# A change to a kernel

A Trainium2 kernel in raw Bass. Each change is traced through the code before it is run; then its result is given, and at the end why.

## The inputs

From the reference program:

~~~python
kernel_name = 'mk_vit_tower_d1_tok_img1024_r4_f1b3a9'
~~~

The reference program's inputs, by name, type and shape:

~~~text
x: float32 [32, 3, 96, 96]
L0_tok_W: float32 [256, 768]
L0_tok_b: float32 [256]
L0_tok_class_token: float32 [1, 1, 256]
L0_tok_pos_embedding: float32 [1, 37, 256]
L0_attn_ln1_w: float32 [256]
L0_attn_ln1_b: float32 [256]
L0_attn_q_w: float32 [256, 256]
L0_attn_q_b: float32 [256]
L0_attn_k_w: float32 [256, 256]
L0_attn_k_b: float32 [256]
L0_attn_v_w: float32 [256, 256]
L0_attn_v_b: float32 [256]
L0_attn_o_w: float32 [256, 256]
L0_attn_o_b: float32 [256]
L0_attn_ln2_w: float32 [256]
L0_attn_ln2_b: float32 [256]
L0_attn_fc_w: float32 [1024, 256]
L0_attn_fc_b: float32 [1024]
L0_attn_proj_w: float32 [256, 1024]
L0_attn_proj_b: float32 [256]
L0_ffn_gate_w: float32 [16, 256]
L0_ffn_Wg: float32 [16, 1024, 256]
L0_ffn_Wu: float32 [16, 1024, 256]
L0_ffn_Wd: float32 [16, 256, 1024]
L0_ffn_Sg: float32 [512, 256]
L0_ffn_Su: float32 [512, 256]
L0_ffn_Sd: float32 [256, 512]
~~~

## The kernel

This version passes the check below. Parts that the changes do not touch are left out, as marked.

~~~python
from contextlib import ExitStack
import numpy as np
import concourse.bass as bass
from concourse import mybir
P = 128
IMAGES, GRID, PATCH_K = 32, 36, 768
SEQ = GRID + 1
T = IMAGES * SEQ
TILES = -(-T // P)
TP = TILES * P
D = 256
# ... lines 12 to 18 stand in the diff
C = int(T * 2.0 / E)
HC = C // 2
SH = 512
SC = SH // P
ROW = D + E
BASE = SEQ + 2
BITS = 30
NOWHERE = 4096.0
PAIRS = MC // 2
WGU = 2 * KC * MLP
# ... lines 29 to 32 left out
K_ID, K_TRI = 0, P
K_CHUNK = 2 * P
K_PART = K_CHUNK + TILES * E
K_LIM = K_PART + TILES * E
K_IOTA = K_LIM + TILES * E
KCOLS = K_IOTA + HC
# ... lines 39 to 44 left out
AX = mybir.AxisListType.X
class Step:
    def __init__(self, i, c):
        self.i, self.c, self.par = i, c, c % 2
# ... lines 49 to 54 left out
    def off(self, k):
        return Step(self.i, self.c + k)
    def times(self, per, plus):
        return self.i * (2 * per) + (self.c * per + plus)
def vit_tower(nc, patches, sel, wtok, base, wqkv, bqkv, wo, bo, wfc, wproj, bproj, cols, gate,
              wsh, wsd, wex, consts, out):
    with ExitStack() as ctx:
        def sb(name, shape, dt=F32):
            return ctx.enter_context(nc.sbuf_tensor(name, shape, dt))
        def sem(name):
            return ctx.enter_context(nc.semaphore(name))
# ... lines 66 to 72 stand in the diff
        kst = sb("kst", [P, KCOLS])
        ident = kst[:, K_ID:K_ID + P]
# ... lines 75 to 89 left out
        wsh_s = sb("wsh_s", [P, KC, 2 * SH])
        wsd_s = sb("wsd_s", [P, SC, D])
# ... lines 92 to 94 left out
        h_all = sb("h_all", [P, TILES, D])
# ... lines 96 to 106 left out
        attnT = sb("attnT", [P, KC, P])
        hidT = sb("hidT", [P, MC, P])
# ... lines 109 to 119 stand in the diff
        mx = sb("mx", [P, TILES])
        score = sb("score", [P, TILES, E])
        sums = sb("sums", [P, TILES])
        cand = sb("cand", [P, E], I32)
        flip = sb("flip", [P, E], I32)
        cmp = sb("cmp", [P, TILES, E], BF16)
        ge = sb("ge", [P, TILES, 2, E], BF16)
        gef = sb("gef", [P, 2, TILES, E])
# ... lines 128 to 136 stand in the diff
        o_init = [sb(f"o_init{b}", [P, D]) for b in range(2)]
        slot_g = [sb(f"slot_g{b}_{k}", [HC, 1], U32) for b in range(2) for k in range(2)]
# ... lines 139 to 152 left out
        w_in = {n: sem(f"in_{n}") for n in ("consts", "tok", "qkv", "o", "fc", "proj", "moe")}
# ... lines 154 to 158 left out
        init_out = [sem(f"init_out{b}") for b in range(2)]
        ones_made, casts_made = sem("ones_made"), sem("casts_made")
        tok_done, h_copied = sem("tok_done"), sem("h_copied")
        a_stats, a_rstd, x0_made, xh_made = sem("a_stats"), sem("a_rstd"), sem("x0_made"), sem("xh_made")
# ... lines 163 to 168 stand in the diff
        fc_done, hid_made = sem("fc_done"), sem("hid_made")
        proj_done, hx_made, h2_made = sem("proj_done"), sem("hx_made"), sem("h2_made")
        f_stats, f_rstd, y_made = sem("f_stats"), sem("f_rstd"), sem("y_made")
        y_turned, yT_made = sem("y_turned"), sem("yT_made")
        v_passed, p_passed = sem("v_passed"), sem("p_passed")
        v_chain, p_chain = sem("v_chain"), sem("p_chain")
        logits_done, centred, exps_made, scores_made = sem("logits_done"), sem("centred"), sem("exps_made"), sem("scores_made")
        cmp_made, counted = sem("cmp_made"), sem("counted")
        split_made, prefixed = sem("split_made"), sem("prefixed")
        digits_made, hot_made, slots_done, slots_made = sem("digits_made"), sem("hot_made"), sem("slots_done"), sem("slots_made")
        sgu_done, sgel_made, shid_made = sem("sgu_done"), sem("sgel_made"), sem("shid_made")
        sd_done, init_made = sem("sd_done"), sem("init_made")
        slot_copied = sem("slot_copied")
        row_in = [sem(f"row_in{b}") for b in range(2)]
        x_turned, xgT_made = sem("x_turned"), sem("xgT_made")
        egu_done, egel_made, ehid_made = sem("egu_done"), sem("egel_made"), sem("ehid_made")
# ... lines 185 to 192 stand in the diff
                sp.dma_start(patch_s[s.par][:], patches[s.n]).then_inc(patch_in[s.par], 16)
                sp.dma_start(sel_s[s.par][:], sel[s.n]).then_inc(patch_in[s.par], 16)
            load_patch(Step(0, 0))
            sp.dma_start(wtok_s[:], wtok).then_inc(w_in["tok"], 16)
# ... lines 197 to 203 left out
            def load_gu(s, e):
                sp.dma_start(wex_s[s.par][:, 0:WGU], wex[e, :, 0:WGU]).then_inc(gu_in[s.par], 16)
            def load_dn(s, e):
                sp.dma_start(wex_s[s.par][:, WGU:WEX], wex[e, :, WGU:WEX]).then_inc(dn_in[s.par], 16)
# ... lines 208 to 232 stand in the diff
                sp.wait_ge(init_made, t + 1)
                sp.dma_start(out[t * P:(t + 1) * P, :], o_init[t % 2][:]).then_inc(init_out[t % 2], 16)
            with sp.Fori(0, E // 2 - 1) as i:
                for u in range(2):
# ... lines 237 to 239 left out
                    sp.wait_ge(down_done, s.times(1, 1))
                    load_dn(s, s.n + 2)
        @block.gpsimd
        def _(gp):
# ... lines 244 to 252 stand in the diff
                gp.tensor_scalar(tmp[:, k:k + 1], var, EPS, None, ALU.add).then_inc(p_chain, 1)
                gp.wait_ge(p_chain, base_count(1))
                return gp.tensor_tensor(rstd[:, k:k + 1], tmp[:, k:k + 1], nhalf[:], ALU.pow)
            def norm_c(s, at):
                gp.wait_ge(c_stats, s.times(1, 1))
# ... lines 258 to 263 stand in the diff
                gp.wait_ge(p_chain, at(3))
                gp.tensor_tensor(tmp[:, 5:6], tmp[:, 4:5], mv[:, 0, 1:2], ALU.mult).then_inc(p_chain, 1)
                gp.wait_ge(p_chain, at(4))
                inverse_root(3, tmp[:, 5:6], lambda k: at(4 + k)).then_inc(a_rstd, 1)
            def norm_f(s, at):
                gp.wait_ge(f_stats, s.times(1, 1))
                inverse_root(2, mv[:, 2, 1:2], at).then_inc(f_rstd, 1)
            def sum_hx(s):
# ... lines 272 to 292 stand in the diff
                norm_f(s, lambda k: count + 1 + k)
                count += 2
# ... lines 295 to 328 left out
        def _(act):
# ... lines 330 to 333 left out
            def copy_h(s):
                act.wait_ge(tok_done, s.times(1, 1))
                act.activation(h_all[:, s.n, :], ps_tok[:, 0:D], ACT.Copy).then_inc(h_copied, 1)
            def scale_xh(s):
                act.wait_ge(x0_made, s.times(1, 1))
                act.activation(xh[s.par][:], x_all[:, s.n, :], ACT.Copy, scale=rstd[:, 3:4]).then_inc(xh_made, 1)
# ... lines 340 to 344 left out
            def turn_xn(s):
                act.wait_ge(xh_turned, s.times(1, 1))
                affine(xnT, COL_LN1W, COL_LN1B).then_inc(xnT_made, 1)
            def qkv(s):
# ... lines 349 to 355 stand in the diff
            def turn_attn(s):
                act.wait_ge(attn_turned, s.times(1, 1))
                act.activation(attnT[:].rearrange("p k t -> p (k t)"), ps_tr[:, 0:D], ACT.Copy).then_inc(attnT_made, 1)
            def turn_x2(s):
                act.wait_ge(x2_turned, s.times(1, 1))
                affine(x2T, COL_LN2W, COL_LN2B).then_inc(x2T_made, 1)
            def gelu(s):
                for g in range(2):
                    act.wait_ge(fc_done, s.times(2, g + 1))
                    for k in range(4):
                        m = 4 * g + k
                        last = act.activation(hidT[:, m, :], ps_fc[g][:, k * P:(k + 1) * P], ACT.Gelu,
                                              bias=colc[:, COL_FCB + m:COL_FCB + m + 1])
                    last.then_inc(hid_made, 1)
            def turn_y(s):
                act.wait_ge(y_turned, s.times(1, 1))
                act.activation(yT[:, :, bass.ds(s.n * P, P)], ps_tr[:, 0:D].rearrange("p (k t) -> p k t", k=KC),
                               ACT.Copy).then_inc(yT_made, 1)
# ... lines 374 to 409 stand in the diff
                               ACT.Copy).then_inc(xgT_made, 1)
# ... lines 411 to 418 left out
            def expert(s, first, last):
# ... lines 420 to 435 left out
        def _(ve):
            ve.wait_ge(w_in["consts"], 32)
            ve.tensor_copy(tri_b[:], kst[:, K_TRI:K_TRI + P]).then_inc(casts_made, 1)
            def moments(k, src, at, done):
                ve.sem_inc(v_passed, 1)
                ve.bn_stats(stats[:, k, :], src).then_inc(v_chain, 1)
# ... lines 442 to 471 stand in the diff
            def a_scale(s):
                ve.wait_ge(a_rstd, s.times(1, 1))
                ve.wait_ge(a_stats, s.times(1, 1))
                ve.tensor_scalar(x_all[:, s.n, :], h_all[:, s.n, :], mv[:, 0, 0:1], rstd[:, 0:1],
                                 ALU.subtract, ALU.mult).then_inc(x0_made, 1)
# ... lines 477 to 492 left out
            def f_scale(s, has_older):
                ve.wait_ge(f_rstd, s.times(1, 1))
                ve.wait_ge(f_stats, s.times(1, 1))
                if has_older:
                    ve.wait_ge(y_out[s.par], s.half * 16)
                ve.tensor_scalar(y_s[s.par][:], h_all[:, s.n, :], mv[:, 2, 0:1], rstd[:, 2:3],
                                 ALU.subtract, ALU.mult).then_inc(y_made, 1)
# ... lines 500 to 581 stand in the diff
                chain += 1
                ins.then_inc(v_chain, 1)
                ve.wait_ge(v_chain, chain)
# ... lines 585 to 591 left out
            link(ve.tensor_tensor(score[:], score[:], sums[:].unsqueeze(2).to_broadcast([P, TILES, E]), ALU.mult))
            lim = kst[:, K_LIM:K_LIM + TILES * E].rearrange("p (t e) -> p t e", e=E)
# ... lines 594 to 620 stand in the diff
                ve.tensor_tensor(gef[:, k, :, :], score[:], tb, op)
            ve.wait_ge(prefixed, 1)
            pf = ps_prefix[:, 0:TILES * 2 * E].rearrange("p (t k e) -> p t k e", k=2, e=E)
            link(ve.tensor_copy(cgt[:], ps_count[:, 0:E]))
            link(ve.tensor_tensor(pos[:], pf[:, :, 1, :], cgt[:].unsqueeze(1).to_broadcast([P, TILES, E]), ALU.add))
# ... lines 626 to 632 left out
            for k, col in enumerate((K_CHUNK, K_PART)):
                v = kst[:, col:col + TILES * E].rearrange("p (t e) -> p t e", e=E)
                for b in range(2):
# ... lines 636 to 659 stand in the diff
                ve.wait_ge(egel_made, s.times(PAIRS, p + 1))
                ve.tensor_tensor(hexT[:, 2 * p:2 * p + 2, :].rearrange("p m c -> p (m c)"),
                                 ps_up[p % 2][:, 0:2 * C], gel[p % 2], ALU.mult).then_inc(ehid_made, 1)
# ... lines 663 to 668 left out
            def weigh(s):
# ... lines 670 to 674 left out
                ve.wait_ge(weight_made, s.times(2, 2))
# ... lines 676 to 692 stand in the diff
                expert(Step(i, 3), False, False)
                expert(Step(i, 4), False, False)
# ... lines 695 to 699 left out
        def _(pe):
# ... lines 701 to 704 left out
            def embed(s):
                pe.wait_ge(patch_in[s.par], s.half * 32 + 32)
                if not (isinstance(s.n, int) and s.n == 0):
                    pe.wait_ge(h_copied, s.times(1, 0))
                pe.matmul(ps_tok[:, 0:D], sel_s[s.par][:], base_s[:], start=True, stop=False)
                for k in range(TKC):
                    last = pe.matmul(ps_tok[:, 0:D], patch_s[s.par][:, k, :], wtok_s[:, k, :], start=False, stop=(k == TKC - 1))
                last.then_inc(tok_done, 1)
# ... lines 713 to 746 left out
            def project_mlp(s):
# ... lines 748 to 754 left out
                last.then_inc(proj_done, 1)
# ... lines 756 to 824 stand in the diff
            g = ge[:].rearrange("p t k e -> p (t k e)")
            pe.matmul(ps_prefix[:, 0:TILES * n], tri_b[:], g, start=True, stop=False)
            for t in range(TILES - 1):
                left = TILES - 1 - t
                pe.matmul(ps_prefix[:, (t + 1) * n:TILES * n].rearrange("p (t c) -> p t c", c=n), ones_b[:],
                          g[:, t * n:(t + 1) * n].unsqueeze(1).to_broadcast([P, left, n]),
                          start=False, stop=(t == TILES - 2))
# ... lines 832 to 850 stand in the diff
                pe.wait_ge(row_in[s.par], s.half * 32 + 32)
# ... lines 852 to 856 left out
            def gate_up(s, p):
# ... lines 858 to 862 left out
                for w, dst in ((0, ps_gate), (KC * MLP, ps_up)):
                    for x in range(2):
                        m = 2 * p + x
                        for k in range(KC):
                            lo = w + k * MLP + m * P
# ... lines 868 to 870 left out
            def down(s, p):
# ... lines 872 to 874 left out
                for m in (2 * p, 2 * p + 1):
                    for k in range(KC):
                        lo = WGU + m * D + k * P
# ... lines 878 to 881 left out
            def turn_eo(s):
                pe.wait_ge(eoT_made, s.times(1, 1))
                if not (isinstance(s.n, int) and s.n == 0):
                    pe.wait_ge(eo_made, s.times(2, 0))
                for b in range(2):
# ... lines 887 to 910 stand in the diff
            expert(Step(0, E - 1), False, True)
            down(Step(0, E - 1), PAIRS - 1)
            turn_eo(Step(0, E - 1))
def _lay_out(inp):
# ... lines 915 to 925 left out
    a["sel"] = np.ascontiguousarray(sel.reshape(BASE, TILES, P).transpose(1, 0, 2))
# ... lines 927 to 933 stand in the diff
    a["wo"], a["bo"] = chunks(f["L0_attn_o_w"]), f["L0_attn_o_b"][None]
# ... lines 935 to 968 left out
~~~

## The check

Each version is built for the chip and then run in the instruction-level simulator with its race detector on. The run must end, and the outputs must be finite and agree with the reference within bounds. A version can fail by a data race, a semaphore race, a deadlock, NaN or inf, wrong values, a read of memory that it has not written, or a refusal by the build. The simulator fills memory that was never written with NaN and refuses most reads of bytes that still belong to an earlier tile.

## Change 1, to the kernel above

~~~diff
--- before.py
+++ after.py
@@ -12,7 +12,7 @@
 KC = D // P
 TKC = PATCH_K // P
 H, HD = 16, 16
-HE = HD + 1
+HH = H // 2
 MLP = 1024
 MC = MLP // P
 E = 16
@@ -66,7 +66,10 @@
         bank = [ctx.enter_context(nc.psum_tensor(f"bank{n}", [P, 512], F32)) for n in range(8)]
         ps_tok, ps_tr, ps_qk, ps_v, ps_o = bank[0], bank[1], bank[2], bank[3], bank[4]
         ps_fc, ps_proj = (bank[5], bank[6]), bank[7]
-        ps_logit, ps_count, ps_prefix, ps_slot = bank[0], bank[1], bank[0], bank[1]
+        ps_num = bank[0][:, D:D + HH * HD]
+        ps_logit, ps_count, ps_prefix, ps_slot = bank[0], bank[1], bank[0], bank[1][:, E:5 * E]
+        ps_shared = (bank[2], bank[3], bank[5], bank[6])
+        ps_sd = [bank[b][:, h * D:(h + 1) * D] for b in (4, 7, 5, 6) for h in range(2)]
         ps_gate, ps_up, ps_down = (bank[2], bank[5]), (bank[3], bank[6]), (bank[4], bank[7])
         ps_xt, ps_ot = bank[0], bank[1]
         rows = nc.dram_tensor("token_rows", (TP, ROW), F32).ap()
@@ -109,11 +112,12 @@
         neg = sb("neg", [P, 2 * D])
         expo = sb("expo", [P, 2 * D])
         qk = [sb(f"qk{b}", [P, 2 * D]) for b in range(2)]
-        vx = [sb(f"vx{b}", [P, HE, H]) for b in range(2)]
+        vx = [sb(f"vx{b}", [P, HD, H]) for b in range(2)]
         scratch = sb("scratch", [P, SC * TP])
-        prod = scratch[:, 0:HD * HE * H]
-        kv = sb("kv", [P, HE, HD])
-        num = sb("num", [P, H, HE])
+        prod = [scratch[:, g * HH * D:(g + 1) * HH * D] for g in range(2)]
+        qkt = sb("qkt", [P, H, H])
+        num = sb("num", [P, HH, HD])
+        den = sb("den", [P, H])
         rden = sb("rden", [P, H])
         attn = sb("attn", [P, D])
         yT = sb("yT", [P, KC, TP])
@@ -128,9 +132,10 @@
         pos = sb("pos", [P, TILES, E])
         pos2 = sb("pos2", [P, TILES, E])
         cgt = sb("cgt", [P, E])
-        onehot = sb("onehot", [P, TILES, E // 4, HC], BF16)
+        onehot = [sb(f"onehot{b}", [P, TILES, 2, HC], BF16) for b in range(2)]
         digits = sb("digits", [P, TILES, E, 4], BF16)
         slotf = sb("slotf", [HC, E, 4])
+        warm = sb("warm", [1, 1])
         slot = sb("slot", [HC, E, 2], U32)
         gel_sh = sb("gel_sh", [P, 512])
         hshT = scratch[:].rearrange("p (m t) -> p m t", m=SC)
@@ -163,6 +168,7 @@
         xh_turned, xnT_made = sem("xh_turned"), sem("xnT_made")
         qkv_done, neg_made, exp_made, v_made = sem("qkv_done"), sem("neg_made"), sem("exp_made"), sem("v_made")
         qk_made, attn_made = sem("qk_made"), sem("attn_made")
+        prod_made, num_done = sem("prod_made"), sem("num_done")
         attn_turned, attnT_made, o_done = sem("attn_turned"), sem("attnT_made"), sem("o_done")
         x1_made, c_stats, c_rstd, x2_made = sem("x1_made"), sem("c_stats"), sem("c_rstd"), sem("x2_made")
         x2_turned, x2T_made = sem("x2_turned"), sem("x2T_made")
@@ -185,8 +191,13 @@
         down_done, eoT_made, e_turned, eo_made = sem("down_done"), sem("eoT_made"), sem("e_turned"), sem("eo_made")
         scattered, weight_made = sem("scattered"), sem("weight_made")
         block = ctx.enter_context(nc.Block())
-        SPAN = [(0, 512), (512, 512), (1024, 256)]
-        SHARED = [(lo, n, m) for lo, n in SPAN for m in range(SC)]
+        SPAN = 2 * P
+        SHARED = [(lo, m) for lo in range(0, TP, SPAN) for m in range(SC)]
+        EARLY = 3
+        FILL = [4 * (len(SHARED) - EARLY) * r // BITS for r in range(BITS + 1)]
+        HIDE = {r: [j for j in range(EARLY, len(SHARED))
+                    if min(q for q in range(BITS) if FILL[q + 1] >= 4 * (j - EARLY + 1)) + 2 == r]
+                for r in range(BITS + 2)}
         @block.sync
         def _(sp):
             def load_patch(s):
@@ -208,25 +219,25 @@
             def store_y(s):
                 sp.wait_ge(y_made, s.times(1, 1))
                 sp.dma_start(rows[bass.ds(s.n * P, P), 0:D], y_s[s.par][:]).then_inc(y_out[s.par], 16)
-            def turn(s, first, last):
-                if not last:
-                    sp.wait_ge(tok_done, s.times(1, 1))
-                    load_patch(s.off(2))
-                if not first:
-                    store_y(s.off(-1))
-            turn(Step(0, 0), True, False)
+            def next_patch(s):
+                sp.wait_ge(tok_done, s.times(1, -1))
+                load_patch(s)
+            next_patch(Step(0, 2))
             sp.dma_start(gate_s[:], gate).then_inc(w_in["moe"], 16)
             sp.dma_start(wsh_s[:], wsh).then_inc(w_in["moe"], 16)
             sp.dma_start(wsd_s[:], wsd).then_inc(w_in["moe"], 16)
-            turn(Step(0, 1), False, False)
+            next_patch(Step(0, 3))
+            next_patch(Step(0, 4))
             for e in range(2):
                 load_gu(Step(0, e), e)
                 load_dn(Step(0, e), e)
-            with sp.Fori(0, 3) as i:
-                turn(Step(i, 2), False, False)
-                turn(Step(i, 3), False, False)
-            for c in range(TILES - 2, TILES + 1):
-                turn(Step(0, c), False, True)
+            with sp.Fori(0, 2) as i:
+                for c in (1, 2):
+                    next_patch(Step(i, c + 4))
+                    store_y(Step(i, c - 1))
+            next_patch(Step(0, TILES - 1))
+            for t in range(4, TILES):
+                store_y(Step(0, t))
             sp.wait_ge(scores_made, 1)
             sp.dma_start(rows[:, D:ROW].rearrange("(t p) e -> p t e", p=P), score[:]).then_inc(score_out, 16)
             for t in range(TILES):
@@ -244,9 +255,7 @@
             gp.memset(ones_row[:], 1.0)
             gp.memset(nhalf[:], -0.5)
             gp.memset(ones_b[:], 1.0)
-            for b in range(2):
-                last = gp.memset(vx[b][:], 1.0)
-            last.then_inc(ones_made, 1)
+            gp.memset(warm[:], 0.0).then_inc(ones_made, 1)
             gp.wait_ge(ones_made, 1)
             def inverse_root(k, var, base_count):
                 gp.sem_inc(p_passed, 1)
@@ -258,6 +267,7 @@
                 inverse_root(1, mv[:, 1, 1:2], at).then_inc(c_rstd, 1)
             def norm_a(s, at):
                 gp.wait_ge(a_stats, s.times(1, 1))
+                gp.wait_ge(xh_made, s.times(1, 0))
                 inverse_root(0, mv[:, 0, 1:2], at).then_inc(p_chain, 1)
                 gp.wait_ge(p_chain, at(2))
                 gp.tensor_tensor(tmp[:, 4:5], rstd[:, 0:1], rstd[:, 0:1], ALU.mult).then_inc(p_chain, 1)
@@ -272,21 +282,20 @@
                 gp.wait_ge(x1_made, s.times(1, 1))
                 gp.wait_ge(h2_made, s.times(1, 0))
                 gp.tensor_tensor(hx[:], h_all[:, s.n, :], x_all[:, s.n, :], ALU.add).then_inc(hx_made, 1)
-            norm_a(Step(0, 0), lambda k: k)
-            def turn(s, first):
-                at = lambda k: s.times(7, 3 + k)
-                if not first:
-                    norm_c(s.off(-1), at)
-                    sum_hx(s.off(-1))
-                norm_a(s.off(1), (lambda k: at(1 + k)) if not first else (lambda k: 5 + k))
-                if not first:
-                    norm_f(s.off(-1), lambda k: at(6 + k))
-            turn(Step(0, 0), True)
-            with gp.Fori(0, (TILES - 2) // 2) as i:
-                turn(Step(i, 1), False)
-                turn(Step(i, 2), False)
-            count = 3 + 7 * (TILES - 1)
-            for c in (TILES - 1, TILES):
+            for t in range(3):
+                norm_a(Step(0, t), lambda k, t=t: 5 * t + k)
+            def turn(s):
+                at = lambda k: s.times(7, 8 + k)
+                norm_c(s.off(-1), at)
+                sum_hx(s.off(-1))
+                norm_a(s.off(2), lambda k: at(1 + k))
+                norm_f(s.off(-1), lambda k: at(6 + k))
+            with gp.Fori(0, 3) as i:
+                turn(Step(i, 1))
+                turn(Step(i, 2))
+            turn(Step(0, 7))
+            count = 8 + 7 * 8
+            for c in (TILES - 2, TILES - 1, TILES):
                 s = Step(0, c - 1)
                 norm_c(s, lambda k: count + k)
                 sum_hx(s)
@@ -349,7 +358,7 @@
                 act.wait_ge(qkv_done, s.times(1, 1))
                 act.wait_ge(qk_made, s.times(1, 0))
                 act.activation(neg[:], ps_qk[:], ACT.Relu, scale=-1.0).then_inc(neg_made, 1)
-                act.activation(vx[s.par][:, 0:HD, :].rearrange("p e h -> p (e h)"), ps_v[:, 0:D],
+                act.activation(vx[s.par][:].rearrange("p e h -> p (e h)"), ps_v[:, 0:D],
                                ACT.Copy).then_inc(v_made, 1)
                 act.wait_ge(neg_made, s.times(1, 1))
                 act.activation(expo[:], neg[:], ACT.Exp, scale=-1.0).then_inc(exp_made, 1)
@@ -374,36 +383,52 @@
             act.wait_ge(w_in["consts"], 32)
             copy_h(Step(0, 0))
             scale_xh(Step(0, 0))
+            copy_h(Step(0, 1))
             turn_xn(Step(0, 0))
             act.wait_ge(ones_made, 1)
             qkv(Step(0, 0))
-            def turn(s, first, last):
-                if not first:
+            scale_xh(Step(0, 1))
+            def turn(s, prev, nxt, third):
+                if prev:
                     turn_attn(s.off(-1))
-                if not last:
-                    copy_h(s.off(1))
-                if not first:
+                if nxt:
+                    turn_xn(s.off(1))
+                    qkv(s.off(1))
+                if third:
+                    copy_h(s.off(2))
+                if prev:
                     turn_x2(s.off(-1))
                     gelu(s.off(-1))
-                if not last:
-                    scale_xh(s.off(1))
-                    turn_xn(s.off(1))
-                    qkv(s.off(1))
-                if not first:
+                if third:
+                    scale_xh(s.off(2))
+                if prev:
                     turn_y(s.off(-1))
-            turn(Step(0, 0), True, False)
-            with act.Fori(0, (TILES - 2) // 2) as i:
-                turn(Step(i, 1), False, False)
-                turn(Step(i, 2), False, False)
-            turn(Step(0, TILES - 1), False, True)
-            turn(Step(0, TILES), False, True)
+            def gelu_shared(j):
+                act.wait_ge(sgu_done, j + 1)
+                if j >= 2:
+                    act.wait_ge(shid_made, j - 1)
+                act.activation(gel_sh[:, (j % 2) * SPAN:(j % 2 + 1) * SPAN], ps_shared[j % 4][:, 0:SPAN],
+                               ACT.Gelu).then_inc(sgel_made, 1)
+            turn(Step(0, 0), False, True, True)
+            with act.Fori(0, 3) as i:
+                turn(Step(i, 1), True, True, True)
+                turn(Step(i, 2), True, True, True)
+            turn(Step(0, 7), True, True, True)
+            turn(Step(0, 8), True, True, False)
+            turn(Step(0, 9), True, False, False)
+            s9 = Step(0, TILES - 1)
+            turn_attn(s9)
+            gelu_shared(0)
+            gelu_shared(1)
+            turn_x2(s9)
+            gelu(s9)
+            gelu_shared(2)
+            act.activation(warm[:], warm[:], ACT.Exp)
+            turn_y(s9)
             act.wait_ge(centred, 1)
             act.activation(score[:], score[:], ACT.Exp).then_inc(exps_made, 1)
-            for j, (lo, n, m) in enumerate(SHARED):
-                act.wait_ge(sgu_done, j + 1)
-                if j:
-                    act.wait_ge(shid_made, j)
-                act.activation(gel_sh[:, 0:n], ps_gate[j % 2][:, 0:n], ACT.Gelu).then_inc(sgel_made, 1)
+            for j in range(EARLY, len(SHARED)):
+                gelu_shared(j)
             def turn_x(s):
                 act.wait_ge(x_turned, s.times(1, 1))
                 act.activation(xgT[s.par].rearrange("p k c -> p (k c)"), ps_xt[:, 0:KC * C],
@@ -442,30 +467,33 @@
                 ve.wait_ge(v_chain, at(1))
                 ve.sem_inc(v_passed, 1)
                 ve.bn_aggr(mv[:, k, :], stats[:, k, :]).then_inc(done, 1)
-            def half_kv_product(s, g, at):
-                if g == 0:
-                    ve.wait_ge(v_made, s.times(1, 1))
-                n = HD // 2
-                k = qk[s.par][:, D:2 * D].rearrange("p (d h) -> p d h", h=H)[:, g * n:(g + 1) * n]
-                ve.tensor_tensor(prod4[:, g * n:(g + 1) * n], k.unsqueeze(2).to_broadcast([P, n, HE, H]),
-                                 vx[s.par][:].unsqueeze(1).to_broadcast([P, n, HE, H]), ALU.mult).then_inc(v_chain, 1)
-            def half_kv_sum(s, g, at):
-                n = HD // 2
+            def heads(ap, g):
+                return ap.rearrange("p (h d) -> p h d", d=HD)[:, g * HH:(g + 1) * HH]
+            def qk_product(s, g):
+                q = heads(qk[s.par][:, 0:D], g).unsqueeze(2).to_broadcast([P, HH, H, HD])
+                k = qk[s.par][:, D:2 * D].rearrange("p (j d) -> p j d", d=HD).unsqueeze(1).to_broadcast([P, HH, H, HD])
+                ve.tensor_tensor(prod[g].rearrange("p (h j d) -> p h j d", h=HH, j=H), q, k, ALU.mult).then_inc(v_chain, 1)
+            def qk_sum(s, g, at):
                 ve.wait_ge(v_chain, at)
-                ve.tensor_reduce(kv[:].rearrange("p e d -> p d e")[:, g * n:(g + 1) * n], prod4[:, g * n:(g + 1) * n],
+                ve.tensor_reduce(qkt[:, g * HH:(g + 1) * HH, :], prod[g].rearrange("p (h j d) -> p h j d", h=HH, j=H),
                                  AX, ALU.add).then_inc(v_chain, 1)
-            def half_out_product(s, g, at):
-                n = H // 2
+            def v_product_pe(s, at):
+                ve.wait_ge(v_made, s.times(1, 1))
                 ve.wait_ge(v_chain, at)
-                q = qk[s.par][:, 0:D].rearrange("p (h d) -> p h d", d=HD)[:, g * n:(g + 1) * n]
-                ve.tensor_tensor(prodo[:, g * n:(g + 1) * n], q.unsqueeze(2).to_broadcast([P, n, HE, HD]),
-                                 kv[:].unsqueeze(1).to_broadcast([P, n, HE, HD]), ALU.mult).then_inc(v_chain, 1)
-            def half_out_sum(s, g, at):
-                n = H // 2
+                a = qkt[:, HH:, :].rearrange("p h j -> p j h").unsqueeze(3).to_broadcast([P, H, HH, HD])
+                v = vx[s.par][:].rearrange("p e j -> p j e").unsqueeze(2).to_broadcast([P, H, HH, HD])
+                ve.tensor_tensor(prod[1].rearrange("p (j h e) -> p j h e", j=H, h=HH), a, v, ALU.mult).then_inc(prod_made, 1)
+            def v_product(s, at):
                 ve.wait_ge(v_chain, at)
-                ve.tensor_reduce(num[:, g * n:(g + 1) * n, :], prodo[:, g * n:(g + 1) * n], AX, ALU.add).then_inc(v_chain, 1)
-            prod4 = prod.rearrange("p (d e h) -> p d e h", d=HD, e=HE)
-            prodo = prod.rearrange("p (h e d) -> p h e d", h=H, e=HE)
+                a = qkt[:, 0:HH, :].unsqueeze(2).to_broadcast([P, HH, HD, H])
+                v = vx[s.par][:].unsqueeze(1).to_broadcast([P, HH, HD, H])
+                ve.tensor_tensor(prod[0].rearrange("p (h e j) -> p h e j", h=HH, e=HD), a, v, ALU.mult).then_inc(v_chain, 1)
+            def v_sum(s, at):
+                ve.wait_ge(v_chain, at)
+                ve.tensor_reduce(num[:], prod[0].rearrange("p (h e j) -> p h e j", h=HH, e=HD), AX, ALU.add).then_inc(v_chain, 1)
+            def divide(s, g, src):
+                return ve.tensor_tensor(heads(attn[:], g), src, rden[:, g * HH:(g + 1) * HH].unsqueeze(2).to_broadcast([P, HH, HD]),
+                                        ALU.mult)
             def a_moments(s, at):
                 ve.wait_ge(h_copied, s.times(1, 1))
                 moments(0, h_all[:, s.n, :], at, a_stats)
@@ -500,82 +528,86 @@
             def combine(s):
                 ve.wait_ge(exp_made, s.times(1, 1))
                 ve.scalar_tensor_tensor(qk[s.par][:], ps_qk[:], 0.0, expo[:], ALU.max, ALU.add).then_inc(qk_made, 1)
-            ve.wait_ge(ones_made, 1)
             a_moments(Step(0, 0), lambda k: k)
             a_scale(Step(0, 0))
+            a_moments(Step(0, 1), lambda k: 1 + k)
+            a_scale(Step(0, 1))
             combine(Step(0, 0))
-            CHAIN = 12
-            def turn(s, first, last, attend=True):
-                at0 = 1 if first else None
-                at = (lambda k: 1 + k) if first else (lambda k: s.times(CHAIN, k - 1))
+            CHAIN = 11
+            def turn(s, at, prev, nxt, third):
                 n = 0
-                if attend:
-                    ve.wait_ge(qk_made, s.times(1, 1))
-                    half_kv_product(s, 0, None)
+                def gain():
+                    nonlocal n
                     n += 1
-                    p0 = n
-                if not first:
+                    return at(n)
+                ve.wait_ge(qk_made, s.times(1, 1))
+                qk_product(s, 1)
+                product1 = gain()
+                qk_product(s, 0)
+                product0 = gain()
+                if prev:
                     c_moments(s.off(-1), lambda k, n=n: at(n + k))
-                    n += 1
-                if attend:
-                    half_kv_product(s, 1, None)
-                    n += 1
-                    p1 = n
-                if not first:
+                    gain()
+                qk_sum(s, 1, product1)
+                sum1 = gain()
+                if prev:
                     c_scale(s.off(-1))
-                if attend:
-                    half_kv_sum(s, 0, at(p0))
-                    n += 1
-                if not last:
-                    a_moments(s.off(1), lambda k, n=n: at(n + k))
-                    n += 1
-                if attend:
-                    half_kv_sum(s, 1, at(p1))
-                    n += 1
-                    k1 = n
-                if not last:
-                    a_scale(s.off(1))
-                if attend:
-                    half_out_product(s, 0, at(k1))
-                    n += 1
-                    o0 = n
-                    half_out_product(s, 1, at(k1))
-                    n += 1
-                    o1 = n
-                if not first:
+                qk_sum(s, 0, product0)
+                sum0 = gain()
+                v_product_pe(s, sum1)
+                if third:
+                    a_moments(s.off(2), lambda k, n=n: at(n + k))
+                    gain()
+                ve.wait_ge(v_chain, sum0)
+                ve.tensor_reduce(den[:], qkt[:], AX, ALU.add).then_inc(v_chain, 1)
+                summed = gain()
+                if nxt:
+                    combine(s.off(1))
+                if third:
+                    a_scale(s.off(2))
+                v_product(s, sum0)
+                product0 = gain()
+                ve.wait_ge(v_chain, summed)
+                ve.reciprocal(rden[:], den[:]).then_inc(v_chain, 1)
+                gain()
+                if prev:
                     f_moments(s.off(-1), lambda k, n=n: at(n + k))
-                    n += 1
-                if attend:
-                    half_out_sum(s, 0, at(o0))
-                    n += 1
-                if not first:
-                    f_scale(s.off(-1), True if not isinstance(s.n, int) else s.n >= 3)
-                if attend:
-                    half_out_sum(s, 1, at(o1))
-                    n += 1
-                    ve.wait_ge(v_chain, at(n))
-                    ve.reciprocal(rden[:], num[:, :, HD]).then_inc(v_chain, 1)
-                    n += 1
-                    ve.wait_ge(v_chain, at(n))
-                    ve.tensor_tensor(attn[:].rearrange("p (h e) -> p h e", h=H), num[:, :, 0:HD],
-                                     rden[:].unsqueeze(2).to_broadcast([P, H, HD]), ALU.mult).then_inc(attn_made, 1)
-                if not last:
-                    combine(s.off(1))
+                    gain()
+                v_sum(s, product0)
+                done = gain()
+                if prev:
+                    f_scale(s.off(-1), not isinstance(s.n, int) or s.n >= 3)
+                ve.wait_ge(v_chain, done)
+                divide(s, 0, num[:])
+                ve.wait_ge(num_done, s.times(1, 1))
+                divide(s, 1, ps_num.rearrange("p (h e) -> p h e", e=HD)).then_inc(attn_made, 1)
                 return n
-            n0 = turn(Step(0, 0), True, False)
-            assert n0 == 10
-            turn(Step(0, 1), False, False)
-            turn(Step(0, 2), False, False)
-            with ve.Fori(0, 3) as i:
-                turn(Step(i, 3), False, False)
-                turn(Step(i, 4), False, False)
-            turn(Step(0, TILES - 1), False, True)
-            chain = CHAIN * (TILES - 1) - 1 + 11
+            chain = 2
+            chain += turn(Step(0, 0), lambda k: 2 + k, False, True, True)
+            assert chain == CHAIN
+            at = lambda s: lambda k: s.times(CHAIN, k)
+            for c in (1, 2):
+                turn(Step(0, c), at(Step(0, c)), True, True, True)
+            with ve.Fori(0, 2) as i:
+                for c in (3, 4):
+                    turn(Step(i, c), at(Step(i, c)), True, True, True)
+            turn(Step(0, 7), at(Step(0, 7)), True, True, True)
+            chain = CHAIN * 8
+            chain += turn(Step(0, 8), lambda k: CHAIN * 8 + k, True, True, False)
+            chain += turn(Step(0, 9), lambda k, c=chain: c + k, True, False, False)
+            def shared_hidden(j):
+                lo, m = SHARED[j]
+                ve.wait_ge(sgel_made, j + 1)
+                ve.tensor_tensor(hshT[:, m, lo:lo + SPAN], ps_shared[j % 4][:, SPAN:2 * SPAN],
+                                 gel_sh[:, (j % 2) * SPAN:(j % 2 + 1) * SPAN], ALU.mult).then_inc(shid_made, 1)
             s9 = Step(0, TILES - 1)
             c_moments(s9, lambda k: chain + k)
             c_scale(s9)
+            shared_hidden(0)
+            shared_hidden(1)
             f_moments(s9, lambda k: chain + 1 + k)
             f_scale(s9, True)
+            shared_hidden(2)
             chain += 2
             def link(ins):
                 nonlocal chain
@@ -594,27 +626,24 @@
             ve.tensor_tensor(score[:], score[:], lim, ALU.min).then_inc(scores_made, 1)
             link(ve.memset(cand[:], 1 << (BITS - 1)))
             ve.wait_ge(scores_made, 1)
-            def shared_hidden(j):
-                lo, n, m = SHARED[j]
-                ve.wait_ge(sgel_made, j + 1)
-                ve.tensor_tensor(hshT[:, m, lo:lo + n], ps_up[j % 2][:, 0:n], gel_sh[:, 0:n], ALU.mult).then_inc(shid_made, 1)
             def shared_out(t):
-                ve.wait_ge(sd_done, t + 1)
+                ve.wait_ge(sd_done, (t | 1) + 1)
                 if t >= 2:
                     ve.wait_ge(init_out[t % 2], 16 * (t // 2))
-                ve.tensor_tensor(o_init[t % 2][:], ps_down[t % 2][:, 0:D], h_all[:, t, :], ALU.add).then_inc(init_made, 1)
+                ve.tensor_tensor(o_init[t % 2][:], ps_sd[t % 8], h_all[:, t, :], ALU.add).then_inc(init_made, 1)
             thr = cand[:].bitcast(F32)
             for r in range(BITS):
                 bit = BITS - 1 - r
                 ve.tensor_tensor(cmp[:], score[:], thr.unsqueeze(1).to_broadcast([P, TILES, E]), ALU.is_ge)\
                   .then_inc(cmp_made, 1)
+                for j in HIDE[r]:
+                    shared_hidden(j)
                 ve.wait_ge(counted, r + 1)
                 link(ve.tensor_scalar(flip[:], ps_count[:, 0:E], C - 0.5, float(1 << bit), ALU.is_lt, ALU.mult))
                 if bit:
-                    link(ve.tensor_scalar(flip[:], flip[:], 1 << (bit - 1), None, ALU.bitwise_or))
-                link(ve.tensor_tensor(cand[:], cand[:], flip[:], ALU.bitwise_xor))
-                if r >= 2 and (r - 2) % 2 == 0 and (r - 2) // 2 < len(SHARED):
-                    shared_hidden((r - 2) // 2)
+                    link(ve.scalar_tensor_tensor(cand[:], flip[:], 1 << (bit - 1), cand[:], ALU.bitwise_or, ALU.bitwise_xor))
+                else:
+                    link(ve.tensor_tensor(cand[:], cand[:], flip[:], ALU.bitwise_xor))
             tb = thr.unsqueeze(1).to_broadcast([P, TILES, E])
             for k, op in enumerate((ALU.is_gt, ALU.is_equal)):
                 ve.tensor_tensor(ge[:, :, k, :], score[:], tb, op).then_inc(split_made, 1)
@@ -636,24 +665,29 @@
                     last = ve.tensor_tensor(digits[:, :, :, 2 * k + b], gef[:, b], v, ALU.mult)
             last.then_inc(digits_made, 1)
             link(ve.scalar_tensor_tensor(flat(pos[:]), flat(gef[:, 1]), -float(HC), flat(pos[:]), ALU.mult, ALU.add))
-            iota = kst[:, K_IOTA:K_IOTA + HC].unsqueeze(1).unsqueeze(1).to_broadcast([P, TILES, E // 4, HC])
-            for q in range(4):
-                if q:
-                    ve.wait_ge(slots_done, q)
-                a = pos[:, :, 4 * q:4 * q + 4].unsqueeze(3).to_broadcast([P, TILES, E // 4, HC])
-                ve.tensor_tensor(onehot[:], a, iota, ALU.is_equal).then_inc(hot_made, 1)
-                if q == 0:
-                    shared_out(0)
-                if q < 3:
-                    shared_out(q + 1)
-            ve.wait_ge(slots_done, 4)
-            link(ve.tensor_copy(slotf[:].rearrange("p e k -> p (e k)"), ps_slot[0:HC, 0:4 * E]))
-            link(ve.scalar_tensor_tensor(slot[:], slotf[:, :, 0:2], float(P), slotf[:, :, 2:4], ALU.mult, ALU.add))
+            iota = kst[:, K_IOTA:K_IOTA + HC].unsqueeze(1).unsqueeze(1).to_broadcast([P, TILES, 2, HC])
+            def hot(q):
+                if q >= 2:
+                    ve.wait_ge(slots_done, q - 1)
+                a = pos[:, :, 2 * q:2 * q + 2].unsqueeze(3).to_broadcast([P, TILES, 2, HC])
+                ve.tensor_tensor(onehot[q % 2][:], a, iota, ALU.is_equal).then_inc(hot_made, 1)
+            def tokens(q):
+                ve.wait_ge(slots_done, q + 1)
+                f = slotf[:, 2 * q:2 * q + 2, :]
+                ve.tensor_copy(f.rearrange("p e k -> p (e k)"), ps_slot[0:HC, 8 * q:8 * q + 8]).then_inc(slots_made, 1)
+                ve.wait_ge(slots_made, q + 1)
+                link(ve.scalar_tensor_tensor(slot[:, 2 * q:2 * q + 2, :], f[:, :, 0:2], float(P), f[:, :, 2:4], ALU.mult, ALU.add))
             def copy_slot(s):
                 for k in range(2):
                     ve.tensor_copy(slot_g[2 * s.par + k][:], slot[:, s.n, k:k + 1]).then_inc(slot_copied, 1)
+            hot(0)
+            hot(1)
+            tokens(0)
             copy_slot(Step(0, 0))
             copy_slot(Step(0, 1))
+            for t in range(4):
+                shared_out(t)
+            tokens(1)
             for t in range(4, TILES):
                 shared_out(t)
             def hidden(s, p):
@@ -676,17 +710,29 @@
                 for k in range(2):
                     ve.tensor_scalar(eo[2 * s.par + k], ps_ot[0:HC, k * D:(k + 1) * D],
                                      weight[2 * s.par + k][:], None, ALU.mult).then_inc(eo_made, 1)
-            def expert(s, first, last):
+            def expert(s, first, last, hots=()):
                 take_weight(s)
                 hidden(s, 0)
+                for q in hots[0:2]:
+                    hot(q)
                 hidden(s, 1)
                 if not first:
                     weigh(s.off(-1))
+                for q in hots[0:2]:
+                    tokens(q)
+                for q in hots[2:4]:
+                    hot(q)
                 hidden(s, 2)
                 if not last:
                     copy_slot(s.off(2))
+                for q in hots[2:4]:
+                    tokens(q)
+                for q in hots[4:6]:
+                    hot(q)
                 hidden(s, 3)
-            expert(Step(0, 0), True, False)
+                for q in hots[4:6]:
+                    tokens(q)
+            expert(Step(0, 0), True, False, range(2, E // 2))
             expert(Step(0, 1), False, False)
             expert(Step(0, 2), False, False)
             with ve.Fori(0, E // 2 - 3) as i:
@@ -756,69 +802,90 @@
             def turn_y(s):
                 pe.wait_ge(y_made, s.times(1, 1))
                 turn_two(y_s[s.par], y_turned)
+            def sum_values(s):
+                pe.wait_ge(prod_made, s.times(1, 1))
+                pe.wait_ge(h_copied, TILES if isinstance(s.n, int) and s.n > TILES - 3 else s.times(1, 3))
+                n = HH * HD
+                for j in range(H):
+                    last = pe.matmul(ps_num, ident, prod[1][:, j * n:(j + 1) * n], start=(j == 0), stop=(j == H - 1))
+                last.then_inc(num_done, 1)
             pe.wait_ge(w_in["tok"], 32)
             embed(Step(0, 0))
+            embed(Step(0, 1))
             pe.wait_ge(w_in["consts"], 32)
             pe.wait_ge(ones_made, 1)
             pe.wait_ge(w_in["qkv"], 32)
             project_qkv(Step(0, 0))
-            def turn(s, first, last):
-                if not first:
+            def turn(s, prev, nxt, third):
+                if prev:
                     project_attn(s.off(-1))
-                if not last:
-                    embed(s.off(1))
-                if not first:
+                if nxt:
+                    project_qkv(s.off(1))
+                if third:
+                    embed(s.off(2))
+                if prev:
                     mlp(s.off(-1))
                     project_mlp(s.off(-1))
-                if not last:
-                    project_qkv(s.off(1))
-                if not first:
+                sum_values(s)
+                if prev:
                     turn_y(s.off(-1))
-            turn(Step(0, 0), True, False)
+            turn(Step(0, 0), False, True, True)
             pe.wait_ge(w_in["o"], 32)
             pe.wait_ge(w_in["fc"], 16)
             pe.wait_ge(w_in["proj"], 32)
-            turn(Step(0, 1), False, False)
-            turn(Step(0, 2), False, False)
             with pe.Fori(0, 3) as i:
-                turn(Step(i, 3), False, False)
-                turn(Step(i, 4), False, False)
-            turn(Step(0, TILES - 1), False, True)
-            turn(Step(0, TILES), False, True)
-            pe.wait_ge(w_in["moe"], 48)
-            pe.wait_ge(yT_made, TILES)
-            pe.wait_ge(h_copied, TILES)
-            for t in range(TILES):
+                turn(Step(i, 1), True, True, True)
+                turn(Step(i, 2), True, True, True)
+            turn(Step(0, 7), True, True, True)
+            turn(Step(0, 8), True, True, False)
+            turn(Step(0, 9), True, False, False)
+            def shared_gate_up(j):
+                lo, m = SHARED[j]
+                if j >= 4:
+                    pe.wait_ge(shid_made, j - 3)
+                for x in range(2):
+                    for k in range(KC):
+                        last = pe.matmul(ps_shared[j % 4][:, x * SPAN:(x + 1) * SPAN],
+                                         wsh_s[:, k, x * SH + m * P:x * SH + (m + 1) * P], yT[:, k, lo:lo + SPAN],
+                                         start=(k == 0), stop=(k == KC - 1))
+                        if x == 1 and k == KC - 1:
+                            last.then_inc(sgu_done, 1)
+                        yield
+            def logits(t):
                 for k in range(KC):
                     last = pe.matmul(ps_logit[:, t * E:(t + 1) * E], yT[:, k, t * P:(t + 1) * P], gate_s[:, k, :],
                                      start=(k == 0), stop=(k == KC - 1))
-            last.then_inc(logits_done, 1)
-            def shared_gate_up(j):
-                lo, n, m = SHARED[j]
-                if j >= 2:
-                    pe.wait_ge(shid_made, j - 1)
-                for w, dst in ((0, ps_gate), (SH, ps_up)):
-                    for k in range(KC):
-                        last = pe.matmul(dst[j % 2][:, 0:n], wsh_s[:, k, w + m * P:w + (m + 1) * P], yT[:, k, lo:lo + n],
-                                         start=(k == 0), stop=(k == KC - 1))
-                        yield
-                last.then_inc(sgu_done, 1)
+                return last
+            s9 = Step(0, TILES - 1)
+            project_attn(s9)
+            pe.wait_ge(w_in["moe"], 48)
+            for j in range(2):
+                for _ in shared_gate_up(j):
+                    pass
+            mlp(s9)
+            project_mlp(s9)
+            for _ in shared_gate_up(2):
+                pass
+            for t in range(TILES - 1):
+                logits(t)
+            turn_y(s9)
+            pe.wait_ge(yT_made, TILES)
+            logits(TILES - 1).then_inc(logits_done, 1)
             def shared_down(t):
-                if t >= 2:
-                    pe.wait_ge(init_made, t - 1)
+                if t >= 8:
+                    pe.wait_ge(init_made, 2)
                 for m in range(SC):
-                    last = pe.matmul(ps_down[t % 2][:, 0:D], hshT[:, m, t * P:(t + 1) * P], wsd_s[:, m, :],
+                    last = pe.matmul(ps_sd[t % 8], hshT[:, m, t * P:(t + 1) * P], wsd_s[:, m, :],
                                      start=(m == 0), stop=(m == SC - 1))
                 last.then_inc(sd_done, 1)
-            pe.wait_ge(h2_made, TILES)
+            filler = (step for j in range(EARLY, len(SHARED)) for step in shared_gate_up(j))
             for r in range(BITS):
                 pe.wait_ge(cmp_made, r + 1)
                 for t in range(TILES):
                     last = pe.matmul(ps_count[:, 0:E], ones_b[:], cmp[:, t, :], start=(t == 0), stop=(t == TILES - 1))
                 last.then_inc(counted, 1)
-                if r % 2 == 0 and r // 2 < len(SHARED):
-                    for _ in shared_gate_up(r // 2):
-                        pass
+                for _ in range(FILL[r + 1] - FILL[r]):
+                    next(filler)
             pe.wait_ge(split_made, 2)
             pe.wait_ge(casts_made, 1)
             n = 2 * E
@@ -832,19 +899,22 @@
             for t in range(TILES):
                 last = pe.matmul(ps_count[:, 0:E], ones_b[:], ge[:, t, 0, :], start=(t == 0), stop=(t == TILES - 1))
             last.then_inc(prefixed, 1)
-            shared_down(0)
-            shared_down(1)
-            pe.wait_ge(digits_made, 1)
-            for q in range(4):
+            def slots(q):
                 pe.wait_ge(hot_made, q + 1)
-                for x in range(E // 4):
-                    e = E // 4 * q + x
+                if q:
+                    pe.wait_ge(slots_made, q)
+                for e in (2 * q, 2 * q + 1):
                     for t in range(TILES):
-                        last = pe.matmul(ps_slot[0:HC, 4 * e:4 * e + 4], onehot[:, t, x, :], digits[:, t, e, :],
+                        last = pe.matmul(ps_slot[0:HC, 4 * e:4 * e + 4], onehot[q % 2][:, t, e % 2, :], digits[:, t, e, :],
                                          start=(t == 0), stop=(t == TILES - 1))
                 last.then_inc(slots_done, 1)
-                if q < 3:
-                    shared_down(2 + q)
+            pe.wait_ge(shid_made, len(SHARED))
+            for t in range(4):
+                shared_down(t)
+            pe.wait_ge(digits_made, 1)
+            slots(0)
+            shared_down(4)
+            slots(1)
             for t in range(5, TILES):
                 shared_down(t)
             def turn_x(s):
@@ -887,24 +957,29 @@
                     for k in range(KC):
                         last = pe.transpose(ps_ot[0:HC, b * D + k * P:b * D + (k + 1) * P], eoT[:, k, b * HC:(b + 1) * HC], ident)
                 last.then_inc(e_turned, 1)
-            def expert(s, first, last):
+            def expert(s, first, last, hots=()):
                 gate_up(s, 0)
                 if not first:
                     down(s.off(-1), PAIRS - 1)
                 gate_up(s, 1)
                 if not first:
                     turn_eo(s.off(-1))
+                for q in hots[0:2]:
+                    slots(q)
                 down(s, 0)
                 gate_up(s, 2)
                 if not last:
                     turn_x(s.off(1))
+                for q in hots[2:4]:
+                    slots(q)
                 down(s, 1)
                 gate_up(s, 3)
+                for q in hots[4:6]:
+                    slots(q)
                 down(s, 2)
             turn_x(Step(0, 0))
             pe.wait_ge(init_made, TILES)
-            pe.wait_ge(shid_made, len(SHARED))
-            expert(Step(0, 0), True, False)
+            expert(Step(0, 0), True, False, range(2, E // 2))
             with pe.Fori(0, E // 2 - 1) as i:
                 expert(Step(i, 1), False, False)
                 expert(Step(i, 2), False, False)
@@ -927,7 +1002,7 @@
     a["wtok"] = chunks(f["L0_tok_W"])
     a["base"] = np.concatenate([f["L0_tok_pos_embedding"][0], f["L0_tok_b"][None], f["L0_tok_class_token"][0]])
     turned = np.arange(D).reshape(H, HD).T.reshape(-1)
-    order = [np.arange(D), turned, turned]
+    order = [np.arange(D), np.arange(D), turned]
     ws = [f["L0_attn_%s_w" % n][o] for n, o in zip("qkv", order)]
     bs = [f["L0_attn_%s_b" % n][o] for n, o in zip("qkv", order)]
     a["wqkv"], a["bqkv"] = chunks(np.concatenate(ws)), np.concatenate(bs)[None]
~~~

### Trace

1. Hunks in order.
- Constants: `HE` goes, `HH = 8` arrives.
- PSUM names: `ps_num` = bank 0 columns 256–383; `ps_slot` = bank 1 columns 16–79; `ps_shared` = banks 2, 3, 5, 6; `ps_sd` = halves of banks 4, 7, 5, 6.
- Buffers: `vx`, `prod`, `qkt`, `num`, `den`, two `onehot`, `warm`.
- Semaphores `prod_made`, `num_done`.
- Schedule tables `SPAN`, `SHARED`, `EARLY`, `FILL`, `HIDE`.
- SP: patch loads run further ahead, with y stores.
- GpSimd: `warm` memset, norm order two ahead, counts 5, 7, 64.
- ScalarE: turn order, `gelu_shared`, table warm-up.
- VectorE: attention rewritten, `CHAIN = 11`, shared hidden work moved, bit search fused, slots in pairs.
- PE: `sum_values`, turn order, `shared_gate_up` as a generator, `logits`, `shared_down`, `slots`.
- Host: K is no longer turned.

2. Sizes and algebra. T = 1184, so TILES = 10 and TP = 1280. `scratch` holds 5120 columns and the two `prod` views take 4096. The old ones column gave the sum of q·k over heads; `den` reduces `qkt` over j, the same quantity. K now lies as (j d), matching the unturned order, and V as (e j). `ps_num` receives 16 identity matmuls of 128 columns, (h e). The layouts agree.

3. Does `CHAIN = 11` hold? A full turn has product1, product0, c, sum1, sum0, a, den, v product, reciprocal, f and v sum: 11. Turn 0 lacks c and f: 9, plus 2 from the prologue, is 11, so the assert holds. Turns 1–7 bring 88, turns 8 and 9 add 10 each: 108. `c_moments(s9)` waits 109, `f_moments` 110. On GpSimd three `norm_a` give 15; `s.times(7, 8 + k)` at s = 1 is 15 + k; after seven turns 64, equal to `8 + 7 * 8`.

4. Can bank 0 collide? `sum_values(s)` waits `h_copied` ≥ s + 3, so the copies through tile s + 2 are over; tiles 8 and 9 wait 10. The next `embed` follows `project_attn(s.off(-1))`, which needs the attention output whose last instruction read `ps_num`. Each accumulation group in bank 0 is contiguous on PE, so a `start` there clears no open group.

5. Are the `prod` halves reused safely? `v_product_pe` waits sum1 before overwriting `prod[1]`; PE reads it after `prod_made`; VectorE waits `num_done` before ending the turn. `v_product` runs after the wait on sum0. `v_sum` waits for its product, and `divide` waits `done`, which counts the reciprocal too. These close.

6. Could `project_qkv(1)` in PE turn 0 overwrite `ps_qk` while `combine(0)` reads it? `a_scale(1)` now precedes `combine(0)`, so `xh_made` no longer implies the combine. The body of `project_qkv` is left out, so any wait on `qk_made` there is unseen. This stays open. For later turns `attn_made(s-1)` follows `combine(s)` on VectorE, which orders it.

7. SP order: `next_patch(5)` waits `tok_done` 4, produced by `embed(3)` in PE turn 1. `store_y(3)` stands behind `next_patch(8)`, which waits 7, from `embed(6)` in turn 4; `f_scale(5)` first needs that store in turn 6. Patches 2–9 and stores 0–9 are each issued once. No cycle.

8. Norm buffers: `norm_a(n)` waits `xh_made` ≥ n, so both scales of tile n − 1 have read `rstd` before it is rewritten. `norm_a(2)` needs `scale_xh(1)`, which ScalarE issues after `qkv(0)`; nothing there needs `norm_a(2)`.

9. The tail. `SHARED` has 5 × 4 = 20 entries. PE does j = 0, 1 after `project_attn(s9)`; `turn_attn(s9)` follows `turn_y` of tile 8 on ScalarE, so yT tiles 0–8 exist. VectorE does `shared_hidden(0)`, `(1)` and `(2)`, bringing `shid_made` to 3. Bank 5 for j = 2 follows `project_mlp(s9)`. Entries 3–19 remain.

10. The filler: FILL[r] = 68r // 30, with 68 generator steps for 17 entries. All 68 run by r = 29, so `sgu_done` reaches 20. Who consumes them on VectorE? The only lines are `for j in HIDE[r]: shared_hidden(j)` inside `for r in range(BITS)`, r = 0..29.
- j = 3 needs FILL[q+1] ≥ 4: FILL[1] = 2, FILL[2] = 4, so q = 1 and its round is 3.
- j = 11 needs 36: FILL[15] = 34, FILL[16] = 36, so q = 15, round 17.
- j = 17 needs 60: FILL[26] = 58, FILL[27] = 61, so q = 26, round 28.
- j = 18 needs 64: FILL[28] = 63, FILL[29] = 65, so q = 28, round 30.
- j = 19 needs 68: FILL[29] = 65, FILL[30] = 68, so q = 29, round 31.

`HIDE` has keys up to 31, but the loop ends at 29. Entries 18 and 19 are not issued there.

11. Might they be issued elsewhere? After the loop comes `tb = thr...` at once. The unchanged, left-out lines cannot name `HIDE`, which this change introduces. The hunk offsets agree as well: old 621 maps to new 650 and old 636 to new 665, with nothing inserted between. `shared_hidden` is otherwise called only with 0, 1 and 2. The total on `shid_made` is therefore 3 + 15 = 18.

12. Who waits for more? ScalarE's `gelu_shared(19)` waits `shid_made` ≥ 18, which is met. PE's filler waits at most `shid_made` ≥ 16. After `prefixed`, PE meets `pe.wait_ge(shid_made, len(SHARED))`, that is 20, and the count stays at 18. PE never reaches `slots(0)`. VectorE issues `hot(0)` and `hot(1)`, then `tokens(0)` waits `slots_done` ≥ 1, which only PE raises. SP waits `init_made` ≥ 1, behind that on VectorE. No engine can move.

13. Remaining places. `scalar_tensor_tensor` computes (flip | next bit) ^ cand, the old pair fused. `slots(q)` waits `slots_made` q before writing bank 1 again, and `onehot[q % 2]` waits `slots_done` q − 1. `warm` is written before ScalarE's wait on `ones_made`. These come after or beside the stop and add nothing.

14. Weighing. The open `ps_qk` question of step 6 depends on unseen lines and is only possible. The missing increments of step 10 are certain on every schedule: 18 against a wait for 20. The forecast is a deadlock at PE's wait on `shid_made`, once the bit search is over.

Verdict before the run: it deadlocks (chance of passing: 3 in 100).

### Result

The version deadlocked.

~~~text
DeadlockException: Deadlock detected!
simulate(): machine quiescent with 54 timeline(s) still parked — deadlock:
  core 0 I-154: parked on SemWait { wait: SyncWait { sync_type: semaphore, id: 175, ant_name: Some("init_made"), wait_mode: sem_ge_imm, wait_value: Some(1), wait_reg: None }, receive_overhead_ns: 0 }
  core 0 I-1790: parked on SemWait { wait: SyncWait { sync_type: semaphore, id: 169, ant_name: Some("slots_done"), wait_mode: sem_ge_imm, wait_value: Some(1), wait_reg: None }, receive_overhead_ns: 7 }
  core 0 I-3176: parked on SemWait { wait: SyncWait { sync_type: semaphore, id: 173, ant_name: Some("shid_made"), wait_mode: sem_ge_imm, wait_value: Some(20), wait_reg: None }, receive_overhead_ns: 29 }
[cut]
~~~

## Trying a fix

Step 10 found this fault: I-3176's parked wait for `shid_made` 20 is PE's `len(SHARED)` wait, held at 18. I-1790 (`slots_done` 1) and I-154 (`init_made` 1) wait behind it; the message is cut after that. VectorE must issue `HIDE` keys 30 and 31 before `tokens(0)`.

~~~diff
--- before.py
+++ after.py
@@ -645,4 +645,7 @@
                 else:
                     link(ve.tensor_tensor(cand[:], cand[:], flip[:], ALU.bitwise_xor))
+            for r in range(BITS, BITS + 2):
+                for j in HIDE[r]:
+                    shared_hidden(j)
             tb = thr.unsqueeze(1).to_broadcast([P, TILES, E])
             for k, op in enumerate((ALU.is_gt, ALU.is_equal)):
~~~

Entries 18 and 19 raise `shid_made` to 20. Their inputs need only PE's filler and `gelu_shared`, so no new cycle arises. Code past the old stop now runs first: `tokens(7)` reads bank 1 after `hidden(0, 3)`, while `turn_eo(0)` writes that bank after waiting only on `eoT_made`. If left-out lines do not order those two, a race shows; that is the main doubt. Chance of passing: 64 in 100.

The patched version failed with a data race.

~~~text
PsumBankConflict: PSUM bank conflict (core 0): PE WRITE(bank1) and the earlier DVE READ(bank1) both use PSUM bank 1, partitions 0-31, and nothing orders them: the earlier instruction is DVE instruction #410 and engine PE is only synchronized with DVE instructions through #408. Two engines may not access one 2048-byte PSUM bank within the same 32-partition quadrant at the same time, reads included and whether or not their bytes overlap (here partitions 0-73 on DVE and 0-73 on PE): the bank is one single-ported RAM per partition and the hardware does not arbitrate. On trn2 the NEFF runs to completion and NRT reports TRAINIUM_NC_ERROR_TYPE_PSUM_COLLISION (NRT_EXEC_COMPLETED_WITH_ERR, code 1004), a colliding read can return corrupted data and a colliding Activation or DVE write is mostly dropped; measured for every pairing of a PE write, an Activation read or write and a DVE read or write in one block, clean across quadrants and across banks. Order the two with a semaphore wait, or put them on different banks. (neuron-cc's scheduler fences such pairs, in a pass concourse does not run; Ti
~~~

### A second try, on top of the first

The deadlock is gone, and a second fault that it hid shows. PE's write and DVE instruction #410's read meet in bank 1, partitions 0-73, hence `HC` = 74. PE is synchronized through #408, likely the `tokens(6)` copy that `slots(7)` awaits by `slots_made` ≥ 7; #409 is then its `scalar_tensor_tensor`, #410 the `tokens(7)` copy. Every `slots(q)` waits for the copy before it, so the unordered write is `turn_eo(0)`, into `ps_ot`, also bank 1. It waits only on `eoT_made`, while `tokens(7)` follows `hidden(0, 3)`. The change set this off by moving `tokens(7)` into `expert(0)`. PE must wait for `slots_made` 8, `E // 2`, before `turn_eo(0)`; ahead of the `Fori` that wait runs once. The message is cut at its end.

~~~diff
--- before.py
+++ after.py
@@ -984,4 +984,5 @@
             pe.wait_ge(init_made, TILES)
             expert(Step(0, 0), True, False, range(2, E // 2))
+            pe.wait_ge(slots_made, E // 2)
             with pe.Fori(0, E // 2 - 1) as i:
                 expert(Step(i, 1), False, False)
~~~

With `slots_made` at 8 the last `ps_slot` copy is over before `expert(1)` begins, so `turn_eo(0)` cannot meet it. VectorE reaches that copy with only `slots(7)` and `hidden(0, 3)` behind it, both fed by PE work issued earlier, so no cycle forms. Later bank 1 reads in `weigh` are covered by `eo_made`. A further hidden fault in the expert loop or wrong values remain possible but unlikely. Chance of passing: 87 in 100.

The patched version passed the check.

The patched version passed, so together the two patches cure both faults; the second hunk was not run without the first, and nothing ran on a chip. The new wait also holds back `gate_up(1, 0)`, `down(0, 3)` and `gate_up(1, 1)`; just before the transposes of `turn_eo(0)` it would hold back less. `slots(0)` alone does not wait on `slots_made`: the line is `if q:`, and no copy out of `ps_slot` comes before it. The try's "only `slots(7)` and `hidden(0, 3)`" leaves out `tokens(6)` and `take_weight(0)`, which VectorE also passes before that copy; the lines of `take_weight` are left out, and the run showed no cycle. The reading of #408 to #410 stays likely.

## Why change 1 failed

For the deadlock the code itself decides: a wait for a higher count than the increments issued is never met. Before the change `SHARED` had 12 entries, two rounds apart from round 2, so the last fell in round 24, inside the loop. A chip would hang too, since no other instruction raises this semaphore.

The second fault has its own rule, which the Trainium skill's page "PSUM — Partial Sum Buffer" gives: a TensorE write and a VectorE read of one bank in one quadrant need a semaphore between them, whatever their bytes. Before the change the copy out of `ps_slot` came before the `shared_out` calls from 4 on, so PE's `pe.wait_ge(init_made, TILES)` put the experts behind it. That wait still stands, but `tokens(2)` to `tokens(7)` now follow the last `shared_out`, and it no longer covers them. Adding the missing increments let the run reach this place; in the patched version the wait for `slots_made` 8 orders it.

The trace in hindsight. The forecast was right, by the real cause. Steps 10 to 12 decided it, and the three printed waits match the chain of step 12. Recounted, 68r // 30 gives 63, 65 and 68 at r = 28, 29 and 30, and the chain counts 88, 108, 109 and 110 hold.

Step 13 was wrong to say that the remaining places "add nothing". It checked only `slots(q)` against bank 1, while `turn_eo(Step(0, 0))` writes that bank too. The first try's run reported the conflict there, which the deadlock had hidden.

Step 11 inferred from hunk offsets and from the new name `HIDE` that no left-out line issues the two entries; the message confirms it. Step 6 rested on the left-out body of `project_qkv` and stayed open. The patched version keeps those lines and passed with the race detector on, which reported no race there.

To carry over. When work is spread over the rounds of a loop by a computed table with a delay, compute the keys of the last entries and compare them with the loop's last round. Then add up the increments actually issued against the final wait on the full count. When reads of a PSUM bank move later, check again every wait that used to put the bank's next writer behind them.
